# A change to a kernel

A Trainium2 kernel in raw Bass. Each change is traced through the code before it is run; then its result is given, and at the end why.

## The inputs

From the reference program:

~~~python
kernel_name = 'mk_hybrid_d1_jaxref_r4_d22c1f'
~~~

The reference program's inputs, by name, type and shape:

~~~text
L0_attn_a_x: float32 [4, 2048, 256]
L0_attn_a_W_q: float32 [256, 256]
L0_attn_a_W_k: float32 [256, 256]
L0_attn_a_W_v: float32 [256, 256]
L0_attn_a_W_o: float32 [256, 256]
L0_attn_a_b_o: float32 [256]
L0_attn_b_time_decay: float32 [256]
L0_attn_b_time_mix_k: float32 [256]
L0_attn_b_time_mix_v: float32 [256]
L0_attn_b_time_mix_r: float32 [256]
L0_attn_b_Wk: float32 [256, 256]
L0_attn_b_Wv: float32 [256, 256]
L0_attn_b_Wr: float32 [256, 256]
L0_attn_b_Wo: float32 [256, 256]
L0_ffn_W_exp: float32 [256, 1024]
L0_ffn_b_exp: float32 [1024]
L0_ffn_up_weights: float32 [10, 512, 2, 2]
L0_ffn_up_bias: float32 [1024]
L0_ffn_down_weights: float32 [10, 512, 2, 2]
L0_ffn_W_con: float32 [1024, 256]
L0_ffn_b_con: float32 [256]
L0_ffn_down_bias: float32 [256]
~~~

## The kernel

This version passes the check below. Parts that the changes do not touch are left out, as marked.

~~~python
from contextlib import ExitStack
import concourse.bass as bass
# ... lines 3 to 8 stand in the diff
P = 128
BATCH, SEQ, D = 4, 2048, 256
HEADS, HD = 16, 16
HID = 1024
STAGES = 10
CT = D // P
HT = HID // P
BLK = 512
TT = BLK // P
BPS = SEQ // BLK
NBLK = BATCH * BPS
# ... lines 20 to 31 left out
class Steps:
    LEAD = 38
    RING = 3
    PBUF = 8
    def __init__(self):
# ... lines 37 to 39 left out
        self.first = {}
# ... lines 41 to 43 left out
        for g in range(GROUPS):
            self.first[g] = len(self.tiles)
            for r in range(2 * g + 1):
                kind = "full" if r < 2 * g else "diag"
# ... lines 48 to 53 left out
                late = 2 + (kind == "diag")
# ... lines 55 to 100 left out
    def add(self, kind, step, what):
        self.plan.setdefault(kind, []).append((step, what))
    def due(self, kind, step, u, before=True, after=True):
# ... lines 104 to 109 left out
    def ring_due(self, step, u):
        s = step % self.n
        end = (self.ring_of_step + [len(self.ring)])[s + 1]
        for at in range(self.ring_of_step[s], end):
            rel, kind, number = self.ring[at]
# ... lines 115 to 117 left out
    def before(self, at, v):
        rel = self.ring[at][0]
        for back in range(self.RING, 4 * self.RING):
            lap, place = divmod(at - back, len(self.ring))
            other, kind, number = self.ring[place]
# ... lines 123 to 128 left out
    def banks_due(self, step, u, after=True):
# ... lines 130 to 134 left out
ST = Steps()
def wait(eng, sem, value):
    if isinstance(value, int) and value <= 0:
        return
    eng.wait_ge(sem, value)
# ... lines 140 to 145 left out
def consts_phase(nc, k, w):
    with ExitStack() as ctx:
        sb = lambda n, s, d=F32: ctx.enter_context(nc.sbuf_tensor(n, s, d))
        ps = lambda n, s, d=F32: ctx.enter_context(nc.psum_tensor(n, s, d))
        sem = lambda n: ctx.enter_context(nc.semaphore(n))
# ... lines 151 to 154 left out
        low = [sb(f"low{i}", [P, HID]) for i in range(2)]
        low_up = sb("low_up", [P, HID])
        low_down = sb("low_down", [P, HID])
        product = sb("product", [P, 2, HID])
        exp_rows = sb("exp_rows", [P, CT, HID])
        exp_cols = sb("exp_cols", [P, HT, D + 1])
        up_x = [sb(f"up_x{i}", [P, HT, D + 1]) for i in range(2)]
        down_x = [sb(f"down_x{i}", [P, HT, D + 1]) for i in range(2)]
        scaled = sb("scaled", [P, HT, D + 1])
        up_bias = sb("up_bias_cols", [P, HT])
# ... lines 165 to 170 stand in the diff
        square_loaded = sem("c_square_loaded")
        rows_loaded = sem("c_rows_loaded")
# ... lines 173 to 191 left out
        down_applied = sem("c_down_applied")
        down_copied = sem("c_down_copied")
# ... lines 194 to 199 stand in the diff
        def pair(stage, n):
            s = 2 ** (stage - LOW)
# ... lines 202 to 204 left out
        def _(sp):
# ... lines 206 to 221 left out
            for i, m in enumerate((w.b_o, w.b_con, w.down_bias)):
                sp.dma_start(rows[:, i], m.rearrange("(o n) -> o n", o=1)).then_inc(rows_loaded, 16)
            sp.dma_start(k.w_o[:], w.W_o.rearrange("(t p) n -> p t n", p=P)).then_inc(small_loaded, 16)
            for i, m in enumerate((w.time_decay, w.time_mix_v, w.time_mix_r)):
                sp.dma_start(k.channel[:, i, :], m.rearrange("(t p) -> p t", p=P),
                             allow_slow_non_contiguous=True).then_inc(small_loaded, 16)
# ... lines 228 to 233 stand in the diff
            pool.wait_ge(ident_step, 1)
            pool.affine_select(out=k.ident[:], in_=k.ident[:], compare_op=ALU.not_equal, fill=1.0, base=0,
# ... lines 236 to 248 left out
            pool.tensor_tensor(rows[:, 1], rows[:, 1], rows[:, 2], ALU.add).then_inc(rows_added, 1)
# ... lines 250 to 254 left out
        def _(dve):
            count = [0]
            def high_stages(which, x, stages, base):
                for m, stage in enumerate(stages):
                    src, dst = x[m % 2], x[(m + 1) % 2]
                    for n in range(PAIRS):
                        a, b = pair(stage, n)
                        for r, out in enumerate((a, b)):
# ... lines 263 to 265 left out
                            dve.scalar_tensor_tensor(
                                dst[:, out, 0:wide], src[:, b, 0:wide],
                                high_w[:, which, stage - LOW, n, rc:rc + 1], scaled[:, 2 * n + r, 0:wide],
                                ALU.mult, ALU.add).then_inc(high_done, 1)
                    dve.wait_ge(high_done, base + (m + 1) * PAIRS * 2)
            def low_stages(which, out):
# ... lines 272 to 275 left out
                for m in range(LOW):
# ... lines 277 to 290 left out
                    for c in range(2):
                        part = weights[:, :, c] if which == 0 else weights[:, c]
                        half = v[:, c].unsqueeze(1).broadcast_to(shape)
                        dve.tensor_tensor(product[:, c].rearrange("p (r b s) -> p r b s", r=2, s=s), part, half,
                                          ALU.mult).then_inc(low_step, 1)
                        count[0] += 1
                    dve.wait_ge(low_step, count[0])
                    dve.tensor_tensor(o, product[:, 0].rearrange("p (r b s) -> p r b s", r=2, s=s),
                                      product[:, 1].rearrange("p (r b s) -> p r b s", r=2, s=s),
                                      ALU.add).then_inc(low_stage, 1)
# ... lines 301 to 307 left out
            dve.tensor_tensor(k.hidden_bias[:], up_x[HIGH % 2][:, :, D], up_bias[:], ALU.add).then_inc(bias_ready, 1)
            dve.wait_ge(bias_ready, 1)
        @block.scalar
        def _(act):
# ... lines 312 to 315 left out
            for m, stage in enumerate(range(STAGES - 1, LOW - 1, -1)):
                if m:
                    act.wait_ge(high_done, m * PAIRS * 2)
                for n in range(PAIRS):
                    a, _ = pair(stage, n)
# ... lines 321 to 323 left out
            for t in range(2):
                act.wait_ge(turned, t + 1)
                act.activation(exp_cols[:, 4 * t:4 * t + 4, 0:D],
                               bank[:, 2 * t:2 * t + 2, :].rearrange("p b (t n) -> p (b t) n", n=D),
                               ACT.Copy).then_inc(exp_copied, 1)
# ... lines 329 to 333 left out
            act.activation(k.w_vo[:], bank[:, 6].rearrange("p (a n) -> p a n", a=CT), ACT.Copy).then_inc(vo_copied, 1)
            act.wait_ge(small_loaded, 5 * 16)
            act.activation(k.channel[:, 3, :], k.channel[:, 0, :], ACT.Exp).then_inc(k.setup_done, 1)
            act.wait_ge(k.setup_done, 1)
            act.activation(k.channel[:, 4, :], k.channel[:, 3, :], ACT.Exp, scale=-1.0).then_inc(k.setup_done, 1)
            for t in range(HT):
                act.wait_ge(applied, t + 1)
                act.activation(up_x[0][:, t], bank[:, t, 0:D + 1], ACT.Copy).then_inc(up_copied, 1)
            for m, stage in enumerate(range(LOW, STAGES)):
                act.wait_ge(up_copied, HT)
# ... lines 344 to 347 left out
                for n in range(PAIRS):
                    a, _ = pair(stage, n)
                    for r in range(2):
                        act.activation(scaled[:, 2 * n + r], up_x[m % 2][:, a], ACT.Copy,
# ... lines 352 to 362 stand in the diff
        @block.tensor
        def _(pe):
            pe.wait_ge(ident_step, 2)
            pe.wait_ge(exp_loaded, 2 * 16)
            for t in range(HT):
                for c in range(CT):
                    ins = pe.transpose(bank[:, t // 2, (t % 2) * D + c * P:(t % 2) * D + (c + 1) * P],
# ... lines 370 to 393 left out
            pe.wait_ge(up_copied, HT)
# ... lines 395 to 405 left out
def project_phase(nc, k, w):
    with ExitStack() as ctx:
        sb = lambda n, s, d=F32: ctx.enter_context(nc.sbuf_tensor(n, s, d))
        sem = lambda n: ctx.enter_context(nc.semaphore(n))
# ... lines 410 to 412 left out
        x_in = sb("a_x", [P, 2, TT, D])
# ... lines 414 to 421 left out
        p_turn = ctx.enter_context(nc.psum_tensor("a_turn", [P, CT, BLK], F32))
        p_qk = ctx.enter_context(nc.psum_tensor("a_qk", [P, 2 * CT, BLK], F32))
        p_v = ctx.enter_context(nc.psum_tensor("a_v", [P, TT, D], F32))
        x_loaded = [sem(f"a_x_loaded{i}") for i in range(2)]
        stat_step = sem("a_stat_step")
        stats_done = sem("a_stats_done")
        eps_added = sem("a_eps_added")
        rstd_done = sem("a_rstd_done")
        xn_done = sem("a_xn_done")
# ... lines 431 to 439 left out
        stored = [sem(f"a_stored{i}") for i in range(2)]
# ... lines 441 to 450 left out
        def is_last(b, j):
            return isinstance(b, int) and (b, j) == (BATCH - 1, BPS - 1)
        @block.sync
        def _(sp):
# ... lines 455 to 458 left out
            def store(b, j):
# ... lines 460 to 467 left out
                for m in range(2 * CT):
                    dst = k.q_parts if m < CT else k.k_parts
                    sp.dma_start(dst[b * CT + m % CT, :, :, j * BLK:(j + 1) * BLK].rearrange("i r s -> r i s"),
                                 part[:, z, :, m, :]).then_inc(stored[z], 16)
            def load(b, j):
                t = b * BPS + j
                wait(sp, xn_done, TT * (t - 1))
# ... lines 475 to 483 stand in the diff
                    else:
                        store(b - 1, BPS - 1)
            sequences(sp, body)
            store(BATCH - 1, BPS - 1)
            for z in range(2):
# ... lines 489 to 495 stand in the diff
                apart(pool)
# ... lines 497 to 504 stand in the diff
                for m in range(2 * CT):
# ... lines 506 to 513 stand in the diff
                t = b * BPS + j
                z = j % 2
                wait(dve, x_loaded[z], 16 * (b * (BPS // 2) + j // 2 + 1))
                for a in range(TT):
                    dve.bn_stats(stats[:, z, a], x_in[:, z, a]).then_inc(stat_step, 1)
                wait(dve, stat_step, TT * (t + 1))
                wait(dve, rstd_done, t - 1)
                apart(dve)
                for a in range(TT):
                    dve.bn_aggr(mean_var[:, z, a], stats[:, z, a]).then_inc(stats_done, 1)
                wait(dve, stats_done, TT * (t + 1))
                wait(dve, rstd_done, t + 1)
                wait(dve, turned, t - 1)
                for a in range(TT):
                    dve.tensor_scalar(xn[:, z, a], x_in[:, z, a], mean_var[:, z, a, 0:1], rstd[:, z, a:a + 1],
                                      ALU.subtract, ALU.mult).then_inc(xn_done, 1)
            def split(b, j):
                t = b * BPS + j
                z = j % 2
                for m in range(2 * CT):
                    wait(dve, part1, 4 * t + m + 1)
                    wait(dve, part3, 4 * (t - 2) + m + 1) if not (isinstance(t, int) and t < 2) else None
                    dve.tensor_tensor(rest[:, z, m], p_qk[:, m], part[:, z, 0, m], ALU.subtract)\
                        .then_inc(rest_done, 1)
                for m in range(2 * CT):
                    wait(dve, rest_done, 4 * t + m + 1)
                    if m == 0 and not (isinstance(t, int) and t < 2):
# ... lines 541 to 550 stand in the diff
            def turn(b, j):
# ... lines 552 to 555 left out
                for c in range(CT):
                    act.activation(xt[:, z, c], p_turn[:, c], ACT.Copy).then_inc(xt_done, 1)
            def body(b, j):
                t = b * BPS + j
                z = j % 2
                if not is_last(b, j):
                    turn(b, j + 1) if j + 1 < BPS else turn(b + 1, 0)
                for m in range(2 * CT):
                    wait(act, qk_done, 4 * t + m + 1)
                    if m == 0 and not (isinstance(t, int) and t < 2):
                        wait(act, stored[z], 16 * 2 * CT * (b * (BPS // 2) + j // 2))
                    act.activation(part[:, z, 0, m], p_qk[:, m], ACT.Copy).then_inc(part1, 1)
                wait(act, v_done, t + 1)
                for g in range(HG):
                    act.activation(
                        k.v_all[:, b * HG + g, TT * j:TT * j + TT, :] if isinstance(b, int) else
                        k.v_all[:, bass.ds(b * HG + g, 1), TT * j:TT * j + TT, :].rearrange("p u t d -> p (u t) d"),
                        p_v[:, :, g * GH * HD:(g + 1) * GH * HD], ACT.Copy).then_inc(v_copied, 1)
# ... lines 574 to 576 left out
        def _(pe):
            def turn(b, j):
                t = b * BPS + j
                z = j % 2
                wait(pe, xn_done, TT * (t + 1))
# ... lines 582 to 587 left out
            def body(b, j):
                t = b * BPS + j
                z = j % 2
                if not is_last(b, j):
                    turn(b, j + 1) if j + 1 < BPS else turn(b + 1, 0)
                wait(pe, xt_done, CT * (t + 1))
                for m in range(2 * CT):
                    wait(pe, rest_done, 4 * (t - 1) + m + 1) if not (isinstance(t, int) and t < 1) else None
                    for c in range(CT):
                        ins = pe.matmul(p_qk[:, m], w_qk[:, c, m * P:(m + 1) * P], xt[:, z, c],
                                        start=(c == 0), stop=(c == CT - 1))
                    ins.then_inc(qk_done, 1)
                wait(pe, v_copied, HG * t)
                for a in range(TT):
                    for c in range(CT):
                        ins = pe.matmul(p_v[:, a], xt[:, z, c, a * P:(a + 1) * P], w_v[:, c],
                                        start=(c == 0), stop=(c == CT - 1))
                ins.then_inc(v_done, 1)
# ... lines 606 to 608 left out
def attention_phase(nc, k):
    with ExitStack() as ctx:
        sb = lambda n, s, d=F32: ctx.enter_context(nc.sbuf_tensor(n, s, d))
        ps = lambda n, s, d=F32: ctx.enter_context(nc.psum_tensor(n, s, d))
        sem = lambda n: ctx.enter_context(nc.semaphore(n))
# ... lines 614 to 667 left out
        def _(sp):
            def load(u, z):
                wait(sp, score_ready, N * (u - 1))
                apart(sp)
                wait(sp, bank_ready, 2 * N * (u - 1))
                apart(sp)
                for i in range(len(Q_PART)):
                    for dst, src, p in ((q_op, k.q_parts, Q_PART[i]), (k_op, k.k_parts, K_PART[i])):
                        sp.dma_start(dst[z][i * HD:(i + 1) * HD, :, :],
                                     src[u // 2, p, z * GH * HD:(z + 1) * GH * HD]
                                     .rearrange("(h r) s -> r h s", r=HD)).then_inc(loaded[z], 16)
            load(0, 0)
            def step(u, z, s, before, after):
# ... lines 681 to 697 left out
        def _(pool):
# ... lines 699 to 724 left out
            def step(u, z, s, before, after):
                for v, rel in ST.due("values", s, u, False, after):
                    values(v, (z + rel) % 2)
                if 0 <= s < N and ST.tiles[s][0] != "full":
                    kind = ST.tiles[s][0]
# ... lines 730 to 753 left out
        def _(dve):
            def bank_max(v, j, bank):
                g, pieces = ST.banks[j]
                wait(dve, bank_ready, 2 * N * v + j + 1)
                if len(pieces) == 1:
                    h, qb, key, n, _ = pieces[0]
# ... lines 760 to 787 left out
            def step(u, z, s, before, after):
                for v, _, kind, number, at in ST.ring_due(s, u):
                    bank = p_r[:, at % ST.RING]
# ... lines 791 to 799 left out
        def _(act):
            def step(u, z, s, before, after):
# ... lines 802 to 817 left out
        def _(pe):
            pe.wait_ge(ones_made, 5)
            def scores_for_max(v, y, j, bank):
                g, pieces = ST.banks[j]
# ... lines 822 to 834 left out
            def scores(u, z, s):
                kind, g, h, kb = ST.tiles[s]
# ... lines 837 to 857 left out
            def values_product(v, y, g, kind, kb, half, first, rounds, masked):
# ... lines 859 to 873 left out
                if half == 0:
                    if kind == "diag":
                        wait(pe, prob_masked, ST.masked * v + masked)
                    else:
                        wait(pe, prob_ready, N * v + first + GH)
# ... lines 879 to 895 left out
            def turn_shift(v, y, g, bank):
                wait(pe, split_step, 4 * (G * v + g + 1))
                pe.transpose(bank[:, 0:P // 2].bitcast(BF16), shift_cols[:], k.ident_b[:]).then_inc(shift_turned, 1)
            def into_ring(v, rel, z, kind, number, at):
# ... lines 900 to 906 left out
                bank = p_r[:, at % ST.RING]
                {"bank": scores_for_max, "shift": turn_shift, "ctx": turn_ctx}[kind](v, (z + rel) % 2, number, bank)
            def step(u, z, s, before, after):
# ... lines 910 to 914 left out
                for v, rel, *what in ST.due("pv", s, u, before, after):
                    values_product(v, (z + rel) % 2, *what)
                for v, rel, *entry in entries[1:]:
                    into_ring(v, rel, z, *entry)
# ... lines 919 to 941 stand in the diff
        rstd = sb("rstd", [P, 2, TT])
        p_turn = ps("turn", [P, CT, BLK])
# ... lines 944 to 975 stand in the diff
        out_tiles = w.out.rearrange(tiles, n=BPS, p=P)
        LAST = (BATCH - 1, BPS - 1)
        def sequences(eng, body):
            for j in range(BPS):
                body(0, j)
            with eng.Fori(1, BATCH - 1) as b:
                for j in range(BPS):
                    body(b, j)
            for j in range(BPS):
                body(BATCH - 1, j)
        def following(b, j):
            if isinstance(b, int) and (b, j) == LAST:
                return None
            return (b, j + 1) if j + 1 < BPS else (b + 1, 0)
        def resident(t):
# ... lines 991 to 1001 stand in the diff
                wait(sp, turn_a, t - 1)
                apart(sp)
                for g in range(HG):
                    sp.dma_start(side[:, z, :, g * GH * HD:(g + 1) * GH * HD],
                                 k.ctx[b * HG + g, j * BLK:(j + 1) * BLK, :].rearrange("(a p) c -> p a c", p=P))\
                        .then_inc(x_loaded[z], 16)
            def store(b, j):
# ... lines 1009 to 1012 left out
                sp.dma_start(out_tiles[t], side[:, z]).then_inc(stored[z], 16)
            if first:
                sequences(sp, load)
            else:
                sequences(sp, store)
                for z in range(2):
                    sp.wait_ge(stored[z], 16 * NBLK // 2)
        @block.gpsimd
        def _(pool):
            def inverse_std(i, t):
                wait(pool, stats_done[i], TT * (t + 1))
                apart(pool)
                pool.tensor_scalar(var_eps[:, i], mean_var[:, i, :, 1], EPS, None, ALU.add).then_inc(eps_added[i], 1)
                wait(pool, eps_added[i], t + 1)
                pool.tensor_tensor(rstd[:, i], var_eps[:, i], k.minus_half[:], ALU.pow).then_inc(rstd_done[i], 1)
            def body(b, j):
                t = b * BPS + j
                z = j % 2
                if first:
                    wait(pool, x_loaded[z], 16 * (1 + HG) * (b * (BPS // 2) + j // 2 + 1))
                    for a in range(TT):
                        ins = pool.tensor_tensor(x_in[:, z, a], x_in[:, z, a], k.row_bias[:, 0], ALU.add)
                    ins.then_inc(biased, 1)
                else:
                    inverse_std(0, t)
                inverse_std(1, t)
                wait(pool, x_ready, t - 1)
                for a in range(TT):
                    ins = pool.tensor_tensor(x_bias[:, z, a], x_mid[:, z, a], k.row_bias[:, 1], ALU.add)
                ins.then_inc(bias_done, 1)
            sequences(pool, body)
        @block.vector
        def _(dve):
            def norm(i, x, out, t, out_free, out_value):
                for a in range(TT):
                    dve.bn_stats(stats[:, i, a], x[:, a]).then_inc(stat_step[i], 1)
                wait(dve, stat_step[i], TT * (t + 1))
                wait(dve, rstd_done[i], t)
                apart(dve)
                for a in range(TT):
                    dve.bn_aggr(mean_var[:, i, a], stats[:, i, a]).then_inc(stats_done[i], 1)
                wait(dve, stats_done[i], TT * (t + 1))
                wait(dve, rstd_done[i], t + 1)
                wait(dve, out_free, out_value)
                for a in range(TT):
# ... lines 1058 to 1084 stand in the diff
                wait(dve, w_ready, t + 1)
                wait(dve, bias_done, t - 1)
                if first:
                    wait(dve, biased, t + 1)
                    for a in range(2):
                        ins = dve.tensor_tensor(x_mid[:, z, 2 * a:2 * a + 2], p_w[:, 2 * a:2 * a + 2],
                                                x_in[:, z, 2 * a:2 * a + 2], ALU.add)
                    ins.then_inc(w_read, 1)
# ... lines 1093 to 1105 stand in the diff
                else:
                    wait(dve, mid_ready, t + 1)
                norm(1, x_mid[:, z], xn, t, turn_b, t)
# ... lines 1109 to 1115 stand in the diff
                wait(dve, y_ready, t + 1)
                wait(dve, bias_done, t + 1)
                if not first and not (isinstance(t, int) and t < 2):
                    wait(dve, stored[z], 16 * (b * (BPS // 2) + j // 2))
                out = resident(t) if first else side[:, z]
                for a in range(2):
                    ins = dve.tensor_tensor(out[:, 2 * a:2 * a + 2], p_y[:, 2 * a:2 * a + 2],
                                            x_bias[:, z, 2 * a:2 * a + 2], ALU.add)
# ... lines 1124 to 1141 stand in the diff
        def _(act):
            def copy_a(b, j):
                t = b * BPS + j
                wait(act, turn_a, t + 1)
                if first:
                    wait(act, w_ready, t)
                else:
                    wait(act, diffed, CT * t)
                for c in range(CT):
                    ins = act.activation(a_t[:, c], p_turn[:, c], ACT.Copy)
                ins.then_inc(copied_a, 1)
            def copy_b(b, j):
                t = b * BPS + j
# ... lines 1155 to 1162 stand in the diff
                    wait(act, r_ready, t + 1)
                    wait(act, w_read, t)
                    for a in range(2):
                        ins = act.activation(gate[:, 2 * a:2 * a + 2], p_w[:, 2 * a:2 * a + 2], ACT.Sigmoid)
# ... lines 1167 to 1178 stand in the diff
                gelus(b, j, 0, 2)
                if after:
                    copy_a(*after)
                gelus(b, j, 2, 6)
                if after:
                    gate_of(*after)
                gelus(b, j, 6, HT)
                if after:
                    copy_b(*after)
            sequences(act, body)
        @block.tensor
        def _(pe):
            def turns_a(b, j):
                t = b * BPS + j
                z = j % 2
                if first:
# ... lines 1195 to 1205 stand in the diff
                t = b * BPS + j
                wait(pe, xn_done[1], t + 1)
                wait(pe, copied_a, t + 1)
                for c in range(CT):
                    for a in range(TT):
                        ins = pe.transpose(p_turn[:, c, a * P:(a + 1) * P], xn[:, a, c * P:(c + 1) * P], k.ident[:])
# ... lines 1212 to 1216 left out
                                        start=(c == 0), stop=(c == CT - 1))
                return ins
# ... lines 1219 to 1225 stand in the diff
                t = b * BPS + j
                if first:
                    wait(pe, copied_a, t + 1)
                    wait(pe, w_read, t)
# ... lines 1230 to 1255 stand in the diff
            gate_product(0, 0)
            layer_product(0, 0)
            turns_b(0, 0)
            def body(b, j):
                after = following(b, j)
                up(b, j, 0, 2)
                if after:
                    turns_a(*after)
                up(b, j, 2, 6)
                if after:
                    gate_product(*after)
# ... lines 1267 to 1282 stand in the diff
        k.ident_b = sb("ident_b", [P, P], BF16)
        k.causal = sb("causal", [P, P], BF16)
        k.minus_half = sb("minus_half", [P, TT])
        k.row_bias = sb("row_bias", [P, 2, D])
        k.hidden_bias = sb("hidden_bias", [P, HT])
        k.channel = sb("channel", [P, 5, CT])
# ... lines 1289 to 1304 stand in the diff
        "L0_attn_a_W_o": "W_o", "L0_attn_a_b_o": "b_o", "L0_attn_b_time_decay": "time_decay",
        "L0_attn_b_time_mix_k": "time_mix_k", "L0_attn_b_time_mix_v": "time_mix_v",
# ... lines 1307 to 1327 left out
~~~

## The check

Each version is built for the chip and then run in the instruction-level simulator with its race detector on. The run must end, and the outputs must be finite and agree with the reference within bounds. A version can fail by a data race, a semaphore race, a deadlock, NaN or inf, wrong values, a read of memory that it has not written, or a refusal by the build. The simulator fills memory that was never written with NaN and refuses most reads of bytes that still belong to an earlier tile.

## Change 1, to the kernel above

~~~diff
--- before.py
+++ after.py
@@ -3,6 +3,7 @@
 from concourse import mybir
 F32 = mybir.dt.float32
 BF16 = mybir.dt.bfloat16
+F32R = mybir.dt.float32r
 ALU = mybir.AluOpType
 ACT = mybir.ActivationFunctionType
 AX = mybir.AxisListType
@@ -165,6 +166,8 @@
         square = sb("square_weights", [P, 3, CT, D])
         wo_t = sb("wo_turned", [P, CT, D])
         rows = sb("bias_rows", [1, 3, D])
+        up_matrix = sb("up_matrix", [P, CT, HID])
+        down_matrix = sb("down_matrix", [P, HT, D])
         bank = ps("c_bank", [P, 8, 512])
         con_loaded = sem("c_con_loaded")
         exp_loaded = sem("c_exp_loaded")
@@ -194,6 +197,7 @@
         bias_ready = sem("c_bias_ready")
         up_turned = sem("c_up_turned")
         matrix_copied = sem("c_matrix_copied")
+        matrix_stored = sem("c_matrix_stored")
         block = ctx.enter_context(nc.Block())
         PAIRS = HT // 2
         HIGH_OPS = HIGH * PAIRS * 2
@@ -228,6 +232,13 @@
             sp.dma_start(up_bias[:], w.up_bias.rearrange("(t p) -> p t", p=P),
                          allow_slow_non_contiguous=True).then_inc(small_loaded, 16)
             sp.wait_ge(small_loaded, 5 * 16)
+            for t in range(4):
+                sp.wait_ge(down_copied, t + 1)
+                sp.dma_start(k.down_dram[:, 2 * t:2 * t + 2], down_matrix[:, 2 * t:2 * t + 2]).then_inc(matrix_stored, 16)
+            for c in range(CT):
+                sp.wait_ge(matrix_copied, c + 1)
+                sp.dma_start(k.up_dram[:, c], up_matrix[:, c]).then_inc(matrix_stored, 16)
+            sp.wait_ge(matrix_stored, 16 * (4 + CT))
         @block.gpsimd
         def _(pool):
             pool.memset(k.ident[:], 0.0).then_inc(ident_step, 1)
@@ -352,11 +363,11 @@
                                        scale=high_w[:, 0, stage - LOW, n, 2 * r:2 * r + 1]).then_inc(high_scaled, 1)
             for t in range(4):
                 act.wait_ge(down_applied, t + 1)
-                act.activation(k.down_matrix[:, 2 * t:2 * t + 2], bank[:, t].rearrange("p (t n) -> p t n", n=D),
+                act.activation(down_matrix[:, 2 * t:2 * t + 2], bank[:, t].rearrange("p (t n) -> p t n", n=D),
                                ACT.Copy).then_inc(down_copied, 1)
             for c in range(CT):
                 act.wait_ge(up_turned, c + 1)
-                act.activation(k.up_matrix[:, c], bank[:, 4 + 2 * c:6 + 2 * c].rearrange("p b n -> p (b n)"),
+                act.activation(up_matrix[:, c], bank[:, 4 + 2 * c:6 + 2 * c].rearrange("p b n -> p (b n)"),
                                ACT.Copy).then_inc(matrix_copied, 1)
             act.wait_ge(matrix_copied, CT)
             act.wait_ge(down_copied, 4)
@@ -475,9 +486,10 @@
                 apart(sp)
                 sp.dma_start(x_in[:, j % 2], x_tiles[t]).then_inc(x_loaded[j % 2], 16)
             load(0, 0)
+            load(0, 1)
             def body(b, j):
-                if not is_last(b, j):
-                    load(b, j + 1) if j + 1 < BPS else load(b + 1, 0)
+                if not (isinstance(b, int) and b == BATCH - 1 and j >= BPS - 2):
+                    load(b, j + 2) if j + 2 < BPS else load(b + 1, j + 2 - BPS)
                 if not (isinstance(b, int) and (b, j) == (0, 0)):
                     if j:
                         store(b, j - 1)
@@ -489,7 +501,7 @@
                 sp.wait_ge(stored[z], 16 * 2 * CT * NBLK // 2)
         @block.gpsimd
         def _(pool):
-            def body(b, j):
+            def inverse_std(b, j):
                 t = b * BPS + j
                 z = j % 2
                 wait(pool, stats_done, TT * (t + 1))
@@ -497,8 +509,6 @@
                 pool.tensor_scalar(var_eps[:, z], mean_var[:, z, :, 1], EPS, None, ALU.add).then_inc(eps_added, 1)
                 wait(pool, eps_added, t + 1)
                 pool.tensor_tensor(rstd[:, z], var_eps[:, z], k.minus_half[:], ALU.pow).then_inc(rstd_done, 1)
-                if not (isinstance(b, int) and (b, j) == (0, 0)):
-                    split(b, j - 1) if j else split(b - 1, BPS - 1)
             def split(b, j):
                 t = b * BPS + j
                 z = j % 2
@@ -506,8 +516,13 @@
                     wait(pool, part2, 4 * t + m + 1)
                     pool.tensor_tensor(part[:, z, 2, m], rest[:, z, m], part[:, z, 1, m], ALU.subtract)\
                         .then_inc(part3, 1)
+            inverse_std(0, 0)
+            inverse_std(0, 1)
+            def body(b, j):
+                split(b, j)
+                if not (isinstance(b, int) and b == BATCH - 1 and j >= BPS - 2):
+                    inverse_std(b, j + 2) if j + 2 < BPS else inverse_std(b + 1, j + 2 - BPS)
             sequences(pool, body)
-            split(BATCH - 1, BPS - 1)
         @block.vector
         def _(dve):
             def norm(b, j):
@@ -541,10 +556,11 @@
                         wait(dve, stored[z], 16 * 2 * CT * (b * (BPS // 2) + j // 2))
                     dve.tensor_copy(part[:, z, 1, m], rest[:, z, m]).then_inc(part2, 1)
             norm(0, 0)
+            norm(0, 1)
             def body(b, j):
-                if not is_last(b, j):
-                    norm(b, j + 1) if j + 1 < BPS else norm(b + 1, 0)
                 split(b, j)
+                if not (isinstance(b, int) and b == BATCH - 1 and j >= BPS - 2):
+                    norm(b, j + 2) if j + 2 < BPS else norm(b + 1, j + 2 - BPS)
             sequences(dve, body)
         @block.scalar
         def _(act):
@@ -919,23 +935,27 @@
             units(pe, step)
 def block_pass(nc, k, w, first):
     name = "d" if first else "e"
+    norms = (1,) if first else (0, 1)
+    RAW = 4
     with ExitStack() as ctx:
         sb = lambda n, s, d=F32: ctx.enter_context(nc.sbuf_tensor(f"{name}_{n}", s, d))
         ps = lambda n, s, d=F32: ctx.enter_context(nc.psum_tensor(f"{name}_{n}", s, d))
         sem = lambda n: ctx.enter_context(nc.semaphore(f"{name}_{n}"))
-        x_in = sb("x_in", [P, 2, TT, D])
+        x_in = sb("x_in", [P, 2 if first else 1, TT, D])
         side = sb("side", [P, 2, TT, D])
         a_t = sb("a_t", [P, CT, BLK])
-        state = sb("state", [P, CT, 1 + BLK])
-        diff = sb("diff", [P, CT, BLK])
-        v_in = sb("v_in", [P, CT, BLK])
-        r_in = sb("r_in", [P, CT, BLK])
-        gate = sb("gate", [P, TT, D])
+        if not first:
+            state = sb("state", [P, CT, 1 + BLK])
+            diff = sb("diff", [P, CT, BLK])
+            gate = diff[:].rearrange("p c n -> p (c n)").rearrange("p (a n) -> p a n", a=TT)
+            v_in = sb("v_in", [P, CT, BLK])
+            r_in = sb("r_in", [P, CT, BLK])
         x_mid = sb("x_mid", [P, 2, TT, D])
         x_bias = sb("x_bias", [P, 2, TT, D])
         xn = sb("xn", [P, TT, D])
-        x_t = sb("x_t", [P, CT, BLK])
-        hidden = sb("hidden", [P, HT, BLK])
+        x_t = [sb(f"x_t{i}", [P, CT, BLK], F32R) for i in range(2)]
+        hidden = [sb(f"hidden{i}", [P, HT, BLK], F32R) for i in range(2)]
+        gelu = sb("gelu", [P, RAW, BLK])
         stats = sb("stats", [P, 2, TT, 6])
         mean_var = sb("mean_var", [P, 2, TT, 2])
         var_eps = sb("var_eps", [P, 2, TT])
@@ -944,32 +964,40 @@
         p_h = ps("h", [P, 2, BLK])
         p_y = ps("y", [P, TT, D])
         p_w = ps("w", [P, TT, D])
-        x_loaded = [sem(f"x_loaded{i}") for i in range(2)]
-        biased = sem("biased")
         turn_a = sem("turn_a")
         copied_a = sem("copied_a")
         turn_b = sem("turn_b")
         copied_b = sem("copied_b")
         h_ready = sem("h_ready")
-        h_done = sem("h_done")
-        r_ready = sem("r_ready")
-        gate_done = sem("gate_done")
+        low_b = sem("low_b")
+        gelu_done = sem("gelu_done")
+        h_high = sem("h_high")
+        h_low = sem("h_low")
         w_ready = sem("w_ready")
         w_read = sem("w_read")
-        mid_ready = sem("mid_ready")
         bias_done = sem("bias_done")
         y_ready = sem("y_ready")
         x_ready = sem("x_ready")
-        stat_step = [sem(f"stat_step{i}") for i in range(2)]
-        stats_done = [sem(f"stats_done{i}") for i in range(2)]
-        eps_added = [sem(f"eps_added{i}") for i in range(2)]
-        rstd_done = [sem(f"rstd_done{i}") for i in range(2)]
-        xn_done = [sem(f"xn_done{i}") for i in range(2)]
-        carried = sem("carried")
-        summed = sem("summed")
-        diffed = sem("diffed")
-        mixed = sem("mixed")
-        stored = [sem(f"stored{i}") for i in range(2)]
+        stat_step = {i: sem(f"stat_step{i}") for i in norms}
+        stats_done = {i: sem(f"stats_done{i}") for i in norms}
+        eps_added = {i: sem(f"eps_added{i}") for i in norms}
+        rstd_done = {i: sem(f"rstd_done{i}") for i in norms}
+        xn_done = {i: sem(f"xn_done{i}") for i in norms}
+        if first:
+            biased = sem("biased")
+            weights_loaded = [sem(f"weights_loaded{i}") for i in range(4)]
+            weights_high = sem("weights_high")
+            weights_low = sem("weights_low")
+            x_loaded = [sem(f"x_loaded{i}") for i in range(2)]
+        else:
+            r_ready = sem("r_ready")
+            gate_done = sem("gate_done")
+            mid_ready = sem("mid_ready")
+            carried = sem("carried")
+            summed = sem("summed")
+            diffed = sem("diffed")
+            mixed = sem("mixed")
+            stored = [sem(f"stored{i}") for i in range(2)]
         block = ctx.enter_context(nc.Block())
         tiles = "b (n j p) c -> (b n) p j c"
         x_tiles = w.x.rearrange(tiles, n=BPS, p=P)
@@ -991,11 +1019,24 @@
             if isinstance(t, int):
                 return k.x_all[:, t]
             return k.x_all[:, bass.ds(t, 1)].rearrange("p u a n -> p (u a) n")
+        pieces = []
+        for i in range(4):
+            h = i % 2
+            raw = k.x_all[:, NBLK // 2 + i].rearrange("p a n -> p (a n)")
+            if i < 2:
+                pieces.append((k.up_dram[:, h], raw, *[x[:, h] for x in k.up_half]))
+            else:
+                four = slice(h * HT // 2, (h + 1) * HT // 2)
+                pieces.append((k.down_dram[:, four], raw.rearrange("p (t n) -> p t n", n=D),
+                               *[x[:, four] for x in k.down_half]))
         @block.sync
         def _(sp):
             def load(b, j):
                 t = b * BPS + j
                 z = j % 2
+                if (t if isinstance(t, int) else 0) == 1:
+                    for i, (dram, raw, _, _) in enumerate(pieces):
+                        sp.dma_start(raw, dram).then_inc(weights_loaded[i], 16)
                 wait(sp, w_read, t - 1)
                 apart(sp)
                 sp.dma_start(x_in[:, z], x_tiles[t]).then_inc(x_loaded[z], 16)
@@ -1058,27 +1099,46 @@
                     ins = dve.tensor_scalar(out[:, a], x[:, a], mean_var[:, i, a, 0:1], rstd[:, i, a:a + 1],
                                             ALU.subtract, ALU.mult)
                 ins.then_inc(xn_done[i], 1)
-            def decay_sum(b, j):
-                t = b * BPS + j
-                wait(dve, copied_a, t + 1)
-                if j == 0:
-                    dve.memset(state[:, :, 0:1], 0.0).then_inc(carried, 1)
+            def decay_sum(b, j, step):
+                t = b * BPS + j
+                if step == 0:
+                    wait(dve, copied_a, t + 1)
+                    if j == 0:
+                        dve.memset(state[:, :, 0:1], 0.0).then_inc(carried, 1)
+                    else:
+                        dve.tensor_copy(state[:, :, 0:1], state[:, :, BLK:BLK + 1]).then_inc(carried, 1)
+                    wait(dve, carried, t + 1)
+                    for c in range(CT):
+                        dve.tensor_tensor_scan(state[:, c, 1:BLK + 1],
+                                               k.channel[:, 4, c:c + 1].broadcast_to([P, BLK]), a_t[:, c],
+                                               state[:, c, 0:1], ALU.mult, ALU.add).then_inc(summed, 1)
+                elif step == 1:
+                    wait(dve, summed, CT * (t + 1))
+                    for c in range(CT):
+                        dve.tensor_tensor(diff[:, c], a_t[:, c], state[:, c, 0:BLK], ALU.subtract)\
+                            .then_inc(diffed, 1)
                 else:
-                    dve.tensor_copy(state[:, :, 0:1], state[:, :, BLK:BLK + 1]).then_inc(carried, 1)
-                wait(dve, carried, t + 1)
-                for c in range(CT):
-                    dve.tensor_tensor_scan(state[:, c, 1:BLK + 1], k.channel[:, 4, c:c + 1].broadcast_to([P, BLK]),
-                                           a_t[:, c], state[:, c, 0:1], ALU.mult, ALU.add).then_inc(summed, 1)
-                wait(dve, summed, CT * (t + 1))
-                for c in range(CT):
-                    dve.tensor_tensor(diff[:, c], a_t[:, c], state[:, c, 0:BLK], ALU.subtract).then_inc(diffed, 1)
-                wait(dve, diffed, CT * (t + 1))
-                wait(dve, w_ready, t)
-                for c in range(CT):
-                    for m, out in ((2, r_in), (1, v_in)):
+                    m, out = ((2, r_in), (1, v_in))[step - 2]
+                    wait(dve, diffed, CT * (t + 1))
+                    wait(dve, w_ready, t)
+                    for c in range(CT):
                         ins = dve.scalar_tensor_tensor(out[:, c], diff[:, c], k.channel[:, m, c:c + 1],
                                                        state[:, c, 0:BLK], ALU.mult, ALU.add)
-                ins.then_inc(mixed, 1)
+                    ins.then_inc(mixed, 1)
+            def low_half_of_matrices():
+                for i, (_, raw, high, low) in enumerate(pieces):
+                    wait(dve, weights_high, i + 1)
+                    dve.tensor_tensor(low, raw, high, ALU.subtract).then_inc(weights_low, 1)
+            def low_half_of_turned(b, j):
+                t = b * BPS + j
+                for c in range(CT):
+                    wait(dve, copied_b, CT * t + c + 1)
+                    dve.tensor_tensor(x_t[1][:, c], p_turn[:, c], x_t[0][:, c], ALU.subtract).then_inc(low_b, 1)
+            def low_half_of_hidden(b, j, m):
+                t = b * BPS + j
+                wait(dve, h_high, HT * t + m + 1)
+                dve.tensor_tensor(hidden[1][:, m], gelu[:, m % RAW], hidden[0][:, m], ALU.subtract)\
+                    .then_inc(h_low, 1)
             def front(b, j):
                 t = b * BPS + j
                 z = j % 2
@@ -1093,13 +1153,11 @@
                 else:
                     wait(dve, gate_done, t + 1)
                     for a in range(2):
-                        ins = dve.tensor_tensor(diff[:].rearrange("p c n -> p (c n)")[:, a * BLK:(a + 1) * BLK],
-                                                p_w[:, 2 * a:2 * a + 2].rearrange("p a n -> p (a n)"),
-                                                gate[:, 2 * a:2 * a + 2].rearrange("p a n -> p (a n)"), ALU.mult)
+                        ins = dve.tensor_tensor(gate[:, 2 * a:2 * a + 2], p_w[:, 2 * a:2 * a + 2],
+                                                gate[:, 2 * a:2 * a + 2], ALU.mult)
                     ins.then_inc(w_read, 1)
                     wait(dve, w_read, t + 1)
-                    ins = dve.tensor_tensor(x_mid[:, z], diff[:].rearrange("p c n -> p (c n)")
-                                            .rearrange("p (a n) -> p a n", a=TT), resident(t), ALU.add)
+                    ins = dve.tensor_tensor(x_mid[:, z], gate, resident(t), ALU.add)
                 ins.then_inc(mid_ready, 1) if not first else None
                 if first:
                     wait(dve, w_read, t + 1)
@@ -1109,7 +1167,7 @@
             def norm_front(b, j):
                 if not first:
                     t = b * BPS + j
-                    norm(0, resident(t), x_in[:, j % 2], t, turn_a, t - 1)
+                    norm(0, resident(t), x_in[:, 0], t, turn_a, t)
             def back(b, j):
                 t = b * BPS + j
                 z = j % 2
@@ -1124,18 +1182,24 @@
                 ins.then_inc(x_ready, 1)
             norm_front(0, 0)
             if not first:
-                decay_sum(0, 0)
+                for step in range(4):
+                    decay_sum(0, 0, step)
             front(0, 0)
-            if not first:
-                norm_front(0, 1)
+            if first:
+                low_half_of_matrices()
+            norm_front(0, 1)
+            low_half_of_turned(0, 0)
             def body(b, j):
                 after = following(b, j)
+                for m in range(HT):
+                    low_half_of_hidden(b, j, m)
+                    if after and not first and 1 <= m < 5:
+                        decay_sum(*after, m - 1)
                 if after:
-                    if not first:
-                        decay_sum(*after)
                     front(*after)
-                    if not first and following(*after):
+                    if following(*after):
                         norm_front(*following(*after))
+                    low_half_of_turned(*after)
                 back(b, j)
             sequences(dve, body)
         @block.scalar
@@ -1155,8 +1219,7 @@
                 wait(act, turn_b, t + 1)
                 wait(act, h_ready, HT * t)
                 for c in range(CT):
-                    ins = act.activation(x_t[:, c], p_turn[:, c], ACT.Copy)
-                ins.then_inc(copied_b, 1)
+                    act.activation(x_t[0][:, c], p_turn[:, c], ACT.Copy).then_inc(copied_b, 1)
             def gate_of(b, j):
                 if not first:
                     t = b * BPS + j
@@ -1167,12 +1230,23 @@
                     ins.then_inc(gate_done, 1)
             def gelus(b, j, lo, hi):
                 t = b * BPS + j
-                for m in range(lo, hi):
-                    wait(act, h_ready, HT * t + m + 1)
-                    act.activation(hidden[:, m], p_h[:, m % 2], ACT.Gelu, bias=k.hidden_bias[:, m:m + 1])\
-                        .then_inc(h_done, 1)
+                for m in range(lo, hi + (hi == HT)):
+                    if m < HT:
+                        wait(act, h_ready, HT * t + m + 1)
+                        wait(act, h_low, HT * t + m + 1 - RAW)
+                        act.activation(gelu[:, m % RAW], p_h[:, m % 2], ACT.Gelu,
+                                       bias=k.hidden_bias[:, m:m + 1]).then_inc(gelu_done, 1)
+                    if m > 0:
+                        wait(act, gelu_done, HT * t + m)
+                        act.activation(hidden[0][:, m - 1], gelu[:, (m - 1) % RAW], ACT.Copy).then_inc(h_high, 1)
+            def high_half_of_matrices():
+                for i, (_, raw, high, _) in enumerate(pieces):
+                    wait(act, weights_loaded[i], 16)
+                    act.activation(high, raw, ACT.Copy).then_inc(weights_high, 1)
             copy_a(0, 0)
             gate_of(0, 0)
+            if first:
+                high_half_of_matrices()
             copy_b(0, 0)
             def body(b, j):
                 after = following(b, j)
@@ -1195,11 +1269,11 @@
                     wait(pe, x_loaded[z], 16 * (1 + HG) * (b * (BPS // 2) + j // 2 + 1))
                 else:
                     wait(pe, xn_done[0], t + 1)
-                wait(pe, copied_b, t)
+                wait(pe, low_b, CT * t)
                 source = side if first else x_in
                 for c in range(CT):
                     for a in range(TT):
-                        ins = pe.transpose(p_turn[:, c, a * P:(a + 1) * P], source[:, z, a, c * P:(c + 1) * P],
+                        ins = pe.transpose(p_turn[:, c, a * P:(a + 1) * P], source[:, z if first else 0, a, c * P:(c + 1) * P],
                                            k.ident[:])
                 ins.then_inc(turn_a, 1)
             def turns_b(b, j):
@@ -1219,7 +1293,7 @@
             def gate_product(b, j):
                 if not first:
                     t = b * BPS + j
-                    wait(pe, mixed, t + 1)
+                    wait(pe, mixed, 2 * t + 1)
                     wait(pe, w_read, t)
                     rows_product(p_w, r_in, k.w_r).then_inc(r_ready, 1)
             def layer_product(b, j):
@@ -1230,26 +1304,32 @@
                     rows_product(p_w, a_t, k.w_o).then_inc(w_ready, 1)
                 else:
                     wait(pe, gate_done, t + 1)
+                    wait(pe, mixed, 2 * t + 2)
                     rows_product(p_w, v_in, k.w_vo).then_inc(w_ready, 1)
+            HALVES = ((0, 0), (0, 1), (1, 0))
             def up(b, j, lo, hi):
                 t = b * BPS + j
                 if lo == 0:
-                    wait(pe, copied_b, t + 1)
+                    wait(pe, low_b, CT * (t + 1))
+                    if first and not (isinstance(t, int) and t > 0):
+                        wait(pe, weights_low, 4)
                 for m in range(lo, hi):
-                    wait(pe, h_done, HT * t + m - 1)
+                    wait(pe, gelu_done, HT * t + m - 1)
                     for c in range(CT):
-                        ins = pe.matmul(p_h[:, m % 2], k.up_matrix[:, c, m * P:(m + 1) * P], x_t[:, c],
-                                        start=(c == 0), stop=(c == CT - 1))
+                        for l, r in HALVES:
+                            ins = pe.matmul(p_h[:, m % 2], k.up_half[l][:, c, m * P:(m + 1) * P], x_t[r][:, c],
+                                            start=(c == 0 and l + r == 0), stop=(c == CT - 1 and l == 1))
                     ins.then_inc(h_ready, 1)
             def down(b, j, lo, hi):
                 t = b * BPS + j
                 if lo == 0:
-                    wait(pe, h_done, HT * (t + 1))
+                    wait(pe, h_low, HT * (t + 1))
                     wait(pe, x_ready, t)
                 for a in range(lo, hi):
                     for m in range(HT):
-                        ins = pe.matmul(p_y[:, a], hidden[:, m, a * P:(a + 1) * P], k.down_matrix[:, m],
-                                        start=(m == 0), stop=(m == HT - 1))
+                        for l, r in HALVES:
+                            ins = pe.matmul(p_y[:, a], hidden[l][:, m, a * P:(a + 1) * P], k.down_half[r][:, m],
+                                            start=(m == 0 and l + r == 0), stop=(m == HT - 1 and l == 1))
                 if hi == TT:
                     ins.then_inc(y_ready, 1)
             turns_a(0, 0)
@@ -1267,16 +1347,18 @@
                 up(b, j, 6, HT)
                 if after:
                     layer_product(*after)
-                down(b, j, 0, 2)
+                down(b, j, 0, TT - 1)
                 if after:
                     turns_b(*after)
-                down(b, j, 2, TT)
+                down(b, j, TT - 1, TT)
             sequences(pe, body)
 def hybrid_block(nc, w):
     k = Shared()
     k.q_parts = nc.dram_tensor("q_parts", (UNITS // 2, 3, P, SEQ), BF16, kind="Internal").ap()
     k.k_parts = nc.dram_tensor("k_parts", (UNITS // 2, 3, P, SEQ), BF16, kind="Internal").ap()
     k.ctx = nc.dram_tensor("ctx", (UNITS, SEQ, GH * HD), F32, kind="Internal").ap()
+    k.up_dram = nc.dram_tensor("up_matrix_dram", (P, CT, HID), F32, kind="Internal").ap()
+    k.down_dram = nc.dram_tensor("down_matrix_dram", (P, HT, D), F32, kind="Internal").ap()
     with ExitStack() as ctx:
         sb = lambda n, s, d=F32: ctx.enter_context(nc.sbuf_tensor(n, s, d))
         k.ident = sb("ident", [P, P])
@@ -1289,16 +1371,16 @@
         k.w_o = sb("w_o", [P, CT, D])
         k.w_r = sb("w_r", [P, CT, D])
         k.w_vo = sb("w_vo", [P, CT, D])
-        k.up_matrix = sb("up_matrix", [P, CT, HID])
-        k.down_matrix = sb("down_matrix", [P, HT, D])
         k.setup_done = ctx.enter_context(nc.semaphore("setup_done"))
         consts_phase(nc, k, w)
         with nc.sbuf_tensor("v_all", [P, UNITS, KB, GH * HD], F32) as v_all:
             k.v_all = v_all
             project_phase(nc, k, w)
             attention_phase(nc, k)
-        with nc.sbuf_tensor("x_all", [P, NBLK, TT, D], F32) as x_all:
-            k.x_all = x_all
+        with ExitStack() as late:
+            k.x_all = late.enter_context(nc.sbuf_tensor("x_all", [P, NBLK, TT, D], F32))
+            k.up_half = [late.enter_context(nc.sbuf_tensor(f"up_half{i}", [P, CT, HID], F32R)) for i in range(2)]
+            k.down_half = [late.enter_context(nc.sbuf_tensor(f"down_half{i}", [P, HT, D], F32R)) for i in range(2)]
             block_pass(nc, k, w, True)
             block_pass(nc, k, w, False)
 _INS = {"L0_attn_a_x": "x", "L0_attn_a_W_q": "W_q", "L0_attn_a_W_k": "W_k", "L0_attn_a_W_v": "W_v",
~~~

### Trace

1. The hunks in order.
 - F32R added.
 - Consts: `up_matrix`, `down_matrix` become local; semaphore `matrix_stored`; SP stores both to DRAM; ACT writes the local names.
 - Projection: SP, Pool and DVE look ahead two blocks (`load`, `inverse_std`, `norm`).
 - `block_pass` buffers: `x_in` has one slot in pass e; `gate` becomes a view of `diff`; `x_t` and `hidden` become F32R pairs; a four-slot `gelu` ring. Semaphores are re-declared per pass.
 - `pieces` loads the weights through `x_all[:, 8..11]`.
 - DVE: `decay_sum` split in four steps, `mixed` incremented twice per block, low-half subtractions, in-place gate product, new order.
 - ACT: per-bank `copied_b`, gelu plus high copy, matrix high halves.
 - PE: `low_b`, `mixed` 2t+1 and 2t+2, three products each, `down` split 3+1.
 - Shared: DRAM tensors, `up_half`, `down_half`.

2. Consts. ACT increments `down_copied` per pair of tiles; SP waits t+1 and stores `down_matrix[:, 2t:2t+2]`. `matrix_copied` c+1 guards `up_matrix[:, c]`. The last wait is 16*(4+2)=96, the full count, so the DRAM data has landed before the phase ends. Both moved names are written before SP reads them. Closed.

3. Projection, slots. Body t loads t+2 and waits `xn_done` TT*(t+1), which is norm t finished on that slot. For t=0 that is 4, met by the upfront `norm(0, 0)`. Batch ends: body(0,2) loads (1,0), body(2,3) loads (3,1), body(3,1) loads (3,3), and j≥2 of batch 3 loads nothing, so there are 16 loads. Closed.

4. Projection, a cycle? DVE body t runs split t, then norm t+2, needing `rstd_done` t+3. Pool runs split t, fed by `part2` of DVE split t, then `inverse_std` t+2. The norm also waits `turned` t+1, and PE turns block t inside body t-1, fed by norm t from DVE body t-2. PE qk t needs `rest_done` of split t-1. No cycle; the three queues agree.

5. SBUF in pass e, in bytes. Pass tensors: x_in 4096, side 8192, a_t 4096, state 4104, diff 4096, v_in 4096, r_in 4096, x_mid 8192, x_bias 8192, xn 4096, x_t 8192, hidden 32768, gelu 8192, small ones 320: 102728. Persistent: 512+256+256+16+2048+32+40+3*2048=9304. x_all 65536 and halves 32768. The total is 210336. The Trainium skill gives about 208 KiB usable, 212992. It fits with about 2,400 to spare. Pass d is smaller.

6. Weight staging. SP loads into x_all blocks 8 to 11 when t is the integer 1. ACT waits each `weights_loaded` at 16, DVE waits `weights_high` i+1, and PE waits `weights_low` 4 in batch 0. DVE writes resident(8) only many blocks later, behind its own `h_high` waits, which follow PE's wait for `weights_low` 4. ACT's reads precede `weights_high`. Slices: i=2 gives tiles 0:4, i=3 gives 4:8, and raw holds 1024 floats. Closed.

7. Accumulation. `HALVES` starts at (0,0) and ends at (1,0), so start falls only on the first product and stop on the last. In `p_y`, two a share a bank, but a later start comes after the earlier group finished, and the Trainium skill (PSUM) says it clears bits, not data. The `up` outputs are 512 fp32, one bank. Sound.

8. Gelu ring. ACT at m waits `h_low` HT*t+m-3, so slot m%4 has been read for m-4. PE at m waits `gelu_done` HT*t+m-1, freeing the `p_h` bank of m-2. Last trip m=8: ACT only copies tile 7. DVE low 1 needs copy 1, which ACT issues at m=2 after `copy_a`; that needs turns_a of t+1, which PE issues after up 0 and 1. No cycle. The overwrite of `hidden` follows `h_ready` of block t, whose matmuls come after down t-1 in PE order.

9. `p_turn` and `x_t`. turns_a of t waits `low_b` 2t, so both ACT and DVE have finished the previous turn. `copy_b` of t waits `h_ready` 8t, so `x_t` is free; DVE's write to `x_t[1]` follows `copied_b`. DVE reads bank c only after ACT's copy of that bank. Closed.

10. `x_in` with one slot: the norm into it waits `turn_a` t, so the turn of t-1 has read it. `xn_done[0]` t+1 guards the next turn. Closed.

11. The alias. `gate = diff[:]...` puts ACT's sigmoid output over DVE's `diff`. Who must have finished with `diff` before `gate_of(t)` writes? Steps 2 and 3 of `decay_sum(t)` both read `diff[:, c]`: step 2 for `r_in`, step 3 for `v_in`. Each ends in `mixed` +1, giving 2t+1 and 2t+2.
 `gate_of(t)` has `wait(act, r_ready, t + 1)` and `wait(act, w_read, t)`. `r_ready` comes from `gate_product`, which has `wait(pe, mixed, 2 * t + 1)`: for t=0 it is 1, step 2 only. `w_read` t is the previous block. Only `layer_product` waits 2t+2, and it comes after `gate_done`, so after the write.

12. Does another chain cover step 3? At t=0 DVE issues step 3 after step 2, while ACT has done only copy_a(0,0) and then gate_of(0,0). `copy_a` waits `turn_a`, not `mixed`; `diffed` at t=0 is 0. Nothing covers it. Middle trip, body t=5, after=6: ACT reaches gate_of(6) after gelus up to m=5, whose strongest `h_low` wait is 8*5+2=42, DVE's low 1. Step 3 of block 6 runs after low 4, which needs `h_high` 45, the copy ACT makes just before gate_of. `r_ready` 7 rests on `mixed` 13; step 3 makes 14. Again unordered. ACT's first write, gate[:, 0:2], is bytes 0 to 2047 of diff, exactly diff[:, 0], which step 3 reads.
 Engines run independently, and the Trainium skill (big picture) calls unsynchronised access to the same memory a hazard.

13. Could the old ordering have hidden here? The old code incremented `mixed` once, after both outputs, and had a separate `gate`. Both protections are gone. The remaining gate uses close: DVE's in-place product waits `gate_done`, and the sum waits `w_read` t+1.

14. Forecast: slots, space and queues hold, and no cycle appears. The one fault is the write of `gate` by ACT against the step 3 read of `diff` by DVE, present from the first block of pass e. The gate product may in practice take longer than step 3, so values might survive, but no wait orders the pair and the race detector should report it first.

Verdict before the run: it fails with a data race (chance of passing: 6 in 100).

### Result

The version failed with a data race.

~~~text
RaceCondition: Single-core race (core 0)
WRITE(e_diff) without proper synchronization with prior op READ(e_diff) which is DVE instruction #3555, but this WRITE is only synchronized with DVE instructions through #3554.
Prior Instruction I-18629 : DVE TensorScalarPtr wait:S[e_diffed]>=2 out=[dt.float32@e_v_in_set:[[1024, 128], [1, 512]]] in=[dt.float32@e_diff_set:[[1024, 128], [1, 512]], dt.float32@channel_set+2:[[10, 128], [1, 1]], dt.float32@e_state_set:[[1026, 128], [1, 512]]] op0=AluOpType.mult reverse0=False op1=AluOpType.add reverse1=False apply_transpose=False is_tensor_scalar_addr=False is_scalar_tensor_tensor=True is_tensor_tensor_scan=False negate_second_output=False 
Current Instruction I-19864 : ACT Activation wait:S[e_r_ready]>=1 out=[dt.float32@e_diff_set:[[1024, 128], [1, 512]]] in=[dt.float32@e_w_set:[[1024, 128], [1, 512]], 0, 1, 0] func=ActivationFunctionType.Sigmoid 
~~~

## Trying a fix

Steps 11 and 12 found this. DVE #3555 is the step 3 read of `diff[:, 0]` for `v_in`; the ACT Sigmoid write of `gate[:, 0:2]`, holding only `e_r_ready` at 1, is ordered through #3554. `gate_of` must itself wait for `mixed` 2t+2.

~~~diff
--- before.py
+++ after.py
@@ -1225,4 +1225,5 @@
                     t = b * BPS + j
                     wait(act, r_ready, t + 1)
+                    wait(act, mixed, 2 * t + 2)
                     wait(act, w_read, t)
                     for a in range(2):
~~~

Count 2t+2 covers every DVE read of `diff`, while PE may still start at 2t+1. The wait closes no cycle: step 3 of the next block follows low half 4, whose `h_high` 8t+5 comes from the copy ACT issues at m=5, before `gate_of`. Later increments of `mixed` follow the counted ones on DVE. Space is unchanged. What remains is a later fault in pass e that the race hid, or values out of bounds. Chance of passing: 88 in 100.

The patched version passed the check.

The pass confirms that the added wait orders the sigmoid after step 3 and closes no cycle; the patched version was not run on a chip. It cures the fault and gives up the overlap of that sigmoid with step 3. That `gate_of` "must itself wait" is too strict: `wait(pe, mixed, 2 * t + 2)` in `gate_product` would order the sigmoid through `r_ready` as well, but PE could then no longer start at 2t+1. That form was not run.

## Why change 1 failed

The deciding rule is in the code and the message: a write on one engine must be ordered, by its own wait or through a chain of waits, after all the earlier reads of its bytes on other engines, and a wait for the first of two increments covers only what precedes that one. Before, `gate` was a tensor of its own, and the single `mixed` followed both outputs. The Trainium skill's big-picture page calls unsynchronised access to one memory a real hazard. On a chip a late step 3 would mix sigmoid values into `v_in`; whether timing spares it is not run.

The trace in hindsight. The forecast was right, and by the true cause. Step 11 decided it, pairing the `gate` alias with `mixed` 2t+1, and step 12 showed that no other chain covers step 3. The block-6 counts hold on recount: `h_low` 42, `h_high` 45, `mixed` 13 then 14.

The space sum of step 5 also recounts to 210336 bytes, below the about 208 KiB usable.

Step 14's remark that the gate product may outlast step 3 is a guess that no run tests. The patched version differs by one wait, so its pass settles the doubts on space, ring slots, weight staging and cycles under the check; for the chip they are not run.

To carry over. When a buffer becomes a view of another and one completion count is split into several, list every reader of the old buffer and check that the new writer's waits, direct or through a chain, reach the last reader's increment, not just the first.
